# A change to a kernel

A Trainium2 kernel in Tile. Each change is traced through the code before it is run; then its result is given, and at the end why.

## The inputs

The reference program's inputs, by name, type and shape:

~~~text
L0_attn_x: float32 [2, 2048, 256]
L0_attn_w_attn: float32 [256, 768]
L0_attn_w_proj: float32 [256, 256]
L0_attn_lambda_q1: float32 [8]
L0_attn_lambda_q2: float32 [8]
L0_attn_lambda_k1: float32 [8]
L0_attn_lambda_k2: float32 [8]
L0_attn_gamma: float32 [16]
L0_ffn_gate_w: float32 [8, 256]
L0_ffn_beta: float32 [8]
L0_ffn_gate_proj_w: float32 [8, 256, 512]
L0_ffn_up_proj_w: float32 [8, 256, 512]
L0_ffn_down_proj_w: float32 [8, 512, 256]
L0_ffn_shared_gate_w: float32 [1, 256, 512]
L0_ffn_shared_up_w: float32 [1, 256, 512]
L0_ffn_shared_down_w: float32 [1, 512, 256]
L1_attn_in_proj_w: float32 [1024, 256]
L1_attn_conv_w: float32 [512, 1, 4]
L1_attn_conv_b: float32 [512]
L1_attn_x_proj_w: float32 [48, 512]
L1_attn_dt_proj_w: float32 [512, 16]
L1_attn_dt_proj_b: float32 [512]
L1_attn_A_log: float32 [512, 16]
L1_attn_D_skip: float32 [512]
L1_attn_out_proj_w: float32 [256, 512]
L1_ffn_k0: bool [512, 1024]
L1_ffn_k1: bool [1024, 1024]
L1_ffn_k2: bool [1024, 256]
L1_ffn_s0: float32 []
L1_ffn_s1: float32 []
L1_ffn_s2: float32 []
~~~

## The kernel

This version passes the check below.

~~~python
import math
from contextlib import ExitStack
import concourse.bass as bass
import concourse.tile as tile
from concourse import mybir
from concourse.masks import make_identity
from concourse._compat import with_exitstack
F32 = mybir.dt.float32
F32R = mybir.dt.float32r
BF16 = mybir.dt.bfloat16
U8 = mybir.dt.uint8
AF = mybir.ActivationFunctionType
ALU = mybir.AluOpType
AX = mybir.AxisListType
PSUM = bass.MemoryType.PSUM
DRAM = bass.MemoryType.DRAM
P = 128
EPS = 1e-5
LAMBDA_INIT = 0.8 - 0.6 * math.exp(-0.3 * (1 - 1))
MASKED = -(2.0**100)
def new(pool, shape, name, dtype=F32, **kw):
    return pool.tile(shape, dtype, name=name, tag=name, **kw)
def interleave(*sequences):
    order = []
    for k, steps in enumerate(sequences):
        n = len(steps)
        order += [((i + 0.5) / n, k, step) for i, step in enumerate(steps)]
    for _, _, step in sorted(order, key=lambda x: x[:2]):
        step()
@with_exitstack
def block_kernel(ctx: ExitStack, tc: tile.TileContext, t: dict, out: bass.AP):
    nc = tc.nc
    x = t["L0_attn_x"]
    B, S, C = x.shape
    NT = B * S
    NTILE = NT // P
    NBLK = NT // 512
    KC = C // P
    x_t = x.flatten_outer_dims().rearrange("(n p) c -> p n c", p=P)
    out_t = out.flatten_outer_dims().rearrange("(n p) c -> p n c", p=P)
    const = ctx.enter_context(tc.tile_pool(name="const", bufs=1))
    ident = new(const, [P, P], "ident")
    make_identity(nc, ident)
    eps = new(const, [P, 1], "eps")
    nc.gpsimd.memset(eps, EPS)
    accp = ctx.enter_context(tc.tile_pool(name="acc", bufs=1))
    acc = new(accp, [P, NTILE, C], "acc")
    for n in range(NBLK):
        eng = nc.sync if n % 2 == 0 else nc.scalar
        eng.dma_start(acc[:, 4 * n : 4 * n + 4, :], x_t[:, 4 * n : 4 * n + 4, :])
    stat = ctx.enter_context(tc.tile_pool(name="stat", bufs=1))
    mv = new(stat, [P, NTILE, 2], "mv")
    rstd = new(stat, [P, NTILE], "rstd")
    work = ctx.enter_context(tc.tile_pool(name="work", bufs=3))
    def layernorm_stats(n0, n1):
        for n in range(n0, n1):
            st = new(work, [P, nc.vector.BN_STATS_DIM], "bnst")
            nc.vector.bn_stats(st, acc[:, n, :])
            nc.vector.bn_aggr(mv[:, n, :], st)
        nc.scalar.activation(rstd[:, n0:n1], mv[:, n0:n1, 1], AF.Sqrt, bias=eps)
        nc.vector.reciprocal(rstd[:, n0:n1], rstd[:, n0:n1])
    def normalised_transpose(blk, dst, psum_pool, tag):
        xns = []
        for i in range(4):
            n = 4 * blk + i
            xn = new(work, [P, C], "xn", bufs=4)
            nc.vector.tensor_scalar(
                xn, acc[:, n, :], mv[:, n, 0:1], rstd[:, n : n + 1], ALU.subtract, ALU.mult
            )
            xns.append(xn)
        for k in range(KC):
            tp = new(psum_pool, [P, 512], tag)
            for i in range(4):
                nc.tensor.transpose(tp[:, i * P : (i + 1) * P], xns[i][:, k * P : (k + 1) * P], ident)
            if k % 2 == 0:
                nc.scalar.copy(dst[:, k, :], tp)
            else:
                nc.vector.tensor_copy(dst[:, k, :], tp)
    layer0 = ExitStack()
    xp = layer0.enter_context(tc.tile_pool(name="xnT", bufs=1))
    xnT = new(xp, [P, KC, NT], "xnT")
    with tc.tile_pool(name="ps_ln", bufs=4, space=PSUM) as ps:
        step = NTILE // 4
        for q in range(4):
            layernorm_stats(q * step, (q + 1) * step)
            for blk in range(q * step // 4, (q + 1) * step // 4):
                normalised_transpose(blk, xnT[:, :, blk * 512 : (blk + 1) * 512], ps, "tp")
    attention(tc, t, x, acc, xnT, ident, eps)
    w1p = ctx.enter_context(tc.tile_pool(name="w1", bufs=1, side="right"))
    w1 = load_layer1(tc, t, w1p)
    experts(tc, t, acc, xnT)
    layer0.close()
    step = NTILE // 4
    for q in range(4):
        layernorm_stats(q * step, (q + 1) * step)
    layer1(tc, t, B, S, acc, ident, w1, normalised_transpose, out_t)
def attention(tc, t, x, acc, xnT, ident, eps):
    nc = tc.nc
    B, S, C = x.shape
    KC = C // P
    NS = S // P
    NTB = S // 512
    HD = 8
    NG = C // (4 * HD)
    NH = NG * 2
    DV = 2 * HD
    NRING = 11
    R = 4 * HD
    with ExitStack() as ctx:
        wp = ctx.enter_context(tc.tile_pool(name="at_w", bufs=1))
        wqk = new(wp, [P, KC, 2 * C], "wqk")
        wv = new(wp, [P, KC, C], "wv")
        wo = new(wp, [P, KC, C], "wo")
        w_attn = t["L0_attn_w_attn"].rearrange("(k p) e -> p k e", p=P)
        nc.sync.dma_start(wqk, w_attn[:, :, : 2 * C])
        nc.scalar.dma_start(wv, w_attn[:, :, 2 * C :])
        nc.scalar.dma_start(wo, t["L0_attn_w_proj"].rearrange("(k p) e -> p k e", p=P))
        with tc.tile_pool(name="at_wl", bufs=1) as wl:
            gam = new(wl, [P, 1], "gam")
            nc.sync.dma_start(gam, t["gamma_rows"])
            for k in range(KC):
                nc.vector.tensor_scalar(
                    wo[:, k, :], wo[:, k, :], gam, 1.0 - LAMBDA_INIT, ALU.mult, ALU.mult
                )
            lv = new(wl, [P, 4, HD], "lv")
            for i, name in enumerate(("q1", "k1", "q2", "k2")):
                nc.sync.dma_start(lv[:, i, :], t[f"L0_attn_lambda_{name}"].partition_broadcast(P))
            lp = new(wl, [P, 2, HD], "lp")
            nc.vector.tensor_tensor(lp, lv[:, 0::2, :], lv[:, 1::2, :], ALU.mult)
            ls = new(wl, [P, 2], "ls")
            nc.vector.tensor_reduce(ls, lp, AX.X, ALU.add)
            nc.scalar.activation(ls, ls, AF.Exp)
            neglam = new(wp, [P, 1], "neglam")
            nc.vector.tensor_tensor(neglam, ls[:, 1:2], ls[:, 0:1], ALU.subtract)
            nc.vector.tensor_scalar(neglam, neglam, LAMBDA_INIT, None, ALU.subtract)
        identb = new(wp, [P, P], "identb", BF16)
        nc.vector.tensor_copy(identb, ident)
        mask_ts = new(wp, [P, P], "mask_ts", BF16)
        nc.gpsimd.memset(mask_ts, 0.0)
        nc.gpsimd.affine_select(
            out=mask_ts,
            in_=mask_ts,
            compare_op=ALU.is_ge,
            fill=MASKED,
            base=0,
            pattern=[[-1, P]],
            channel_multiplier=1,
        )
        kcs, qsts = [], []
        for i in range(NRING):
            kc = new(wp, [P, 2, 512], f"kc{i}", F32R)
            for r in (R, 64 + R):
                (nc.gpsimd if i % 2 else nc.vector).memset(kc[r : r + 1].bitcast(F32), 1.0)
            kcs.append(kc)
        for i in range(4):
            qsts.append(new(wp, [P, 2, 512], f"qst{i}", F32R))
        dp = ctx.enter_context(tc.tile_pool(name="at_d", bufs=1, space=DRAM))
        sp = ctx.enter_context(tc.tile_pool(name="at_s", bufs=2))
        ps1 = ctx.enter_context(tc.tile_pool(name="at_ps1", bufs=2, space=PSUM))
        ps2 = ctx.enter_context(tc.tile_pool(name="at_ps2", bufs=3, space=PSUM))
        psa = ctx.enter_context(tc.tile_pool(name="at_psa", bufs=1, space=PSUM))
        av = new(psa, [P, 512], "av")
        nc.vector.memset(av, 0.0)
        scratch = {
            (n, b): new(dp, [2 * NH, *dims, S], f"{n}d{b}")
            for n, dims in (("q", (HD, 2)), ("k", (2, HD)))
            for b in range(B)
        }
        def project_qk(b, T):
            cols = slice(b * S + T * 512, b * S + (T + 1) * 512)
            heads = P // HD
            def one(n, e):
                scale = 1.0 / HD if n == "q" else 1.0
                off = C if n == "k" else 0
                pt = new(ps1, [P, 2, 512], "s1")[:, 0]
                for k in range(KC):
                    nc.tensor.matmul(
                        pt,
                        wqk[:, k, off + e * P : off + (e + 1) * P],
                        xnT[:, k, cols],
                        start=(k == 0),
                        stop=(k == KC - 1),
                    )
                parts = new(sp, [P, 2, 512], "parts", F32R)
                nc.scalar.activation(parts[:, 0], pt, AF.Copy, scale=scale)
                nc.vector.scalar_tensor_tensor(
                    parts[:, 1], pt, scale, parts[:, 0].bitcast(F32), ALU.mult, ALU.subtract
                )
                dst = scratch[n, b][e * heads : (e + 1) * heads, :, :, T * 512 : (T + 1) * 512]
                for part in range(2):
                    d = dst[:, :, part] if n == "q" else dst[:, part]
                    nc.sync.dma_start(d, parts[:, part].bitcast(F32))
            return [lambda n=n, e=e: one(n, e) for e in range(KC) for n in "kq"]
        vas = {}
        def project_v(b, T):
            def one(i):
                if i == 0:
                    vas[b, T] = new(sp, [P, 4, NH, DV + 1], "va", bufs=NTB + 1)
                    nc.gpsimd.memset(vas[b, T][:, :, :, DV : DV + 1], 1.0)
                n = b * NS + 4 * T + i
                pt = new(ps1, [P, 2, 512], "s1")[:, 0]
                for k in range(KC):
                    nc.tensor.matmul(
                        pt[:, :C],
                        xnT[:, k, n * P : (n + 1) * P],
                        wv[:, k, :],
                        start=(k == 0),
                        stop=(k == KC - 1),
                    )
                nc.scalar.copy(
                    vas[b, T][:, i, :, 0:DV], pt[:, :C].rearrange("p (h d) -> p h d", d=DV)
                )
            return [lambda i=i: one(i) for i in range(4)]
        def load(grp):
            b, T, g = grp["b"], grp["T"], grp["g"]
            for c in grp["k"] + [grp["q"]]:
                for u, last in users[id(c)]:
                    assert u["at"] >= grp["at"] or u.get("through", -1) >= last
            for j in range(4):
                pair, r = j // 2, 64 * (j % 2)
                kd, qd = scratch["k", b][4 * g + j], scratch["q", b][4 * g + j]
                qd = qd[..., T * 512 : (T + 1) * 512].rearrange("d c n -> (d c) n")
                nc.sync.dma_start(
                    grp["q"][r : r + R, pair].bitcast(F32),
                    qd[None].to_broadcast([2, 2 * HD, 512]),
                )
                kd = kd.rearrange("a d n -> (a d) n")[:, None]
                for ch in range(T + 1):
                    nc.sync.dma_start(
                        grp["k"][ch][r : r + R, pair].bitcast(F32),
                        kd[:, :, ch * 512 : (ch + 1) * 512].to_broadcast([2 * HD, 2, 512]),
                    )
            grp["mpart"] = new(sp, [P, 4, 4, NTB], "mpart")
        def first_pass(grp):
            T = grp["T"]
            def scores(tt, ch, pair):
                last = ch == T
                width = (tt + 1) * P if last else 512
                pt = new(ps1, [P, 2, 512], "s1")
                for i in range(2):
                    r = 64 * i
                    nc.tensor.matmul(
                        pt[:, i, :width],
                        grp["q"][r : r + R, pair, tt * P : (tt + 1) * P],
                        grp["k"][ch][r : r + R, pair, :width],
                        start=True,
                        stop=not last,
                    )
                if last:
                    for i in range(2):
                        nc.tensor.matmul(
                            pt[:, i, tt * P : width], identb, mask_ts, start=False, stop=True
                        )
                nc.vector.tensor_reduce(
                    grp["mpart"][:, tt, 2 * pair : 2 * pair + 2, ch : ch + 1],
                    pt[:, :, :width],
                    AX.X,
                    ALU.max,
                )
            def reduce():
                grp["mneg"] = new(sp, [P, 4, 4], "mneg")
                nc.vector.tensor_reduce(
                    grp["mneg"], grp["mpart"][:, :, :, : T + 1], AX.X, ALU.max, negate=True
                )
            def turn():
                pt = new(ps1, [P, 2, 512], "s1")[:, 0]
                for tt in range(4):
                    nc.tensor.matmul(
                        pt[0:4, tt * P : (tt + 1) * P],
                        grp["mneg"][:, tt, :],
                        ident,
                        start=True,
                        stop=True,
                    )
                mrow = new(sp, [4, 512], "mrow", F32R)
                nc.scalar.copy(mrow, pt[0:4])
                for j in range(4):
                    r = 64 * (j % 2) + R
                    nc.sync.dma_start(
                        grp["q"][r : r + 1, j // 2].bitcast(F32), mrow[j : j + 1].bitcast(F32)
                    )
            steps = [
                lambda tt=tt, ch=ch, pair=pair: scores(tt, ch, pair)
                for ch in range(T + 1)
                for tt in range(4)
                for pair in range(2)
            ]
            return steps + [reduce, turn]
        def second_pass(grp):
            b, T, g = grp["b"], grp["T"], grp["g"]
            nst = 4 * T + 4
            def score(st, j):
                lo = max(0, st - 4 * T) * P
                if (g, st, j) == (0, 0, 0):
                    grp["out"]["ao"] = new(sp, [P, 4, NH, DV], "ao")
                if j == 0:
                    grp[st] = new(sp, [P, 4, 512], "pr")
                pr = grp[st]
                r, pair = 64 * (j % 2), j // 2
                pt = new(ps2, [P, 512], "s2")
                nc.tensor.matmul(
                    pt[:, lo:],
                    grp["k"][st // 4][r : r + R + 1, pair, (st % 4) * P : (st % 4 + 1) * P],
                    grp["q"][r : r + R + 1, pair, lo:],
                    start=True,
                    stop=True,
                )
                nc.scalar.activation(pr[:, j, lo:], pt[:, lo:], AF.Exp)
                if st >= 4 * T:
                    block = pr[:, j, lo : lo + P]
                    nc.gpsimd.affine_select(
                        out=block,
                        in_=block,
                        compare_op=ALU.is_ge,
                        fill=0.0,
                        base=0,
                        pattern=[[1, P]],
                        channel_multiplier=-1,
                    )
            def values(st):
                lo = max(0, st - 4 * T) * P
                pr = grp.pop(st)
                grp["through"] = st
                for j in range(4):
                    nc.tensor.matmul(
                        av[32 * j : 32 * j + DV + 1, lo:],
                        vas[b, st // 4][:, st % 4, 2 * g + j // 2, :],
                        pr[:, j, lo:],
                        start=(st == 0),
                        stop=(st == nst - 1),
                    )
            def copy():
                grp["avs"] = new(sp, [P, 512], "avs")
                nc.scalar.copy(grp["avs"], av)
            def turn():
                pt = new(ps1, [P, 2, 512], "s1")[:, 0]
                for tt in range(4):
                    nc.tensor.transpose(
                        pt[:, tt * P : (tt + 1) * P], grp["avs"][:, tt * P : (tt + 1) * P], ident
                    )
                pt = pt.rearrange("p (t j d) -> p t j d", t=4, j=4)
                r = new(sp, [P, 4, 4, 1], "r")
                nc.vector.reciprocal(r, pt[:, :, :, DV : DV + 1])
                nc.vector.tensor_scalar(r[:, :, 1::2, :], r[:, :, 1::2, :], neglam, None, ALU.mult)
                n = new(sp, [P, 4, 4, DV], "n")
                nc.vector.tensor_tensor(
                    n, pt[:, :, :, 0:DV], r.to_broadcast([P, 4, 4, DV]), ALU.mult
                )
                nc.gpsimd.tensor_tensor(
                    grp["out"]["ao"][:, :, 2 * g : 2 * g + 2, :], n[:, :, 0::2, :], n[:, :, 1::2, :], ALU.add
                )
            return nst, score, values, copy, turn
        def project_out(b, T, out):
            def scale():
                ao = out["ao"]
                sq = new(sp, [P, 4 * NH, DV], "sq", bufs=1)
                a = ao.rearrange("p n h d -> p (n h) d")
                nc.gpsimd.tensor_tensor(sq, a, a, ALU.mult)
                ms = new(sp, [P, 4 * NH], "ms", bufs=1)
                nc.vector.tensor_reduce(ms, sq, AX.X, ALU.add)
                nc.scalar.activation(ms, ms, AF.Sqrt, bias=eps, scale=1.0 / DV)
                nc.vector.reciprocal(ms, ms)
                nc.gpsimd.tensor_tensor(
                    a, a, ms[:, :, None].to_broadcast([P, 4 * NH, DV]), ALU.mult
                )
            oTs = {}
            def turn(i):
                pt = new(ps1, [P, 2, 512], "s1")
                for k in range(KC):
                    nc.tensor.transpose(
                        pt[:, 0, k * P : (k + 1) * P],
                        out["ao"][:, i].rearrange("p h d -> p (h d)")[:, k * P : (k + 1) * P],
                        ident,
                    )
                oTs[i] = new(sp, [P, KC * P], "oT")
                nc.scalar.copy(oTs[i], pt[:, 0, : KC * P])
            def project(i):
                pt = new(ps1, [P, 2, 512], "s1")[:, 0]
                for k in range(KC):
                    nc.tensor.matmul(
                        pt[:, :C],
                        oTs[i][:, k * P : (k + 1) * P],
                        wo[:, k, :],
                        start=(k == 0),
                        stop=(k == KC - 1),
                    )
                n = b * NS + 4 * T + i
                nc.vector.tensor_tensor(acc[:, n, :], acc[:, n, :], pt[:, :C], ALU.add)
            steps = [scale]
            for i in range(4):
                steps += [lambda i=i: turn(i), lambda i=i: project(i)]
            return steps
        LEAD, FETCH = 3, 2
        groups, at = [], 0
        for b in range(B):
            for T in range(NTB):
                for g in range(NG):
                    groups.append(dict(b=b, T=T, g=g, at=at, n=4 * T + 4))
                    at += 4 * T + 4
        users = {}
        beside = []
        def place(begin, end, steps):
            for i, step in enumerate(steps):
                beside.append((begin + (end - begin) * (i + 0.5) / len(steps), len(beside), step))
        ring = 0
        for i, grp in enumerate(groups):
            end = grp["at"] - LEAD
            begin = groups[i - 1]["at"] - LEAD if i else end - grp["n"]
            grp["q"] = qsts[i % 4]
            grp["k"] = [kcs[(ring + c) % NRING] for c in range(grp["T"] + 1)]
            ring += grp["T"] + 1
            for c, tile_ in enumerate(grp["k"]):
                users.setdefault(id(tile_), []).append((grp, 4 * c + 3))
            users.setdefault(id(grp["q"]), []).append((grp, grp["n"] - 1))
            place(begin - FETCH, begin - FETCH, [lambda grp=grp: load(grp)])
            place(begin, end, first_pass(grp))
            if grp["g"] == 0:
                b, T = grp["b"], grp["T"]
                grp["out"] = {}
                before = project_qk(b, T) + project_v(b, T)
                place(begin - FETCH - 2 - 2 * len(before), begin - FETCH - 2, before)
            else:
                grp["out"] = groups[i - 1]["out"]
            if grp["g"] == NG - 1:
                end = grp["at"] + grp["n"]
                place(end + 5, end + 14, project_out(grp["b"], grp["T"], grp["out"]))
        beside.sort(key=lambda x: x[:2])
        def until(time):
            while beside and beside[0][0] <= time:
                beside.pop(0)[2]()
        with tc.manual_schedule(engines={mybir.EngineType.PE}):
            tail = None
            for grp in groups:
                nst, score, values, copy, turn = second_pass(grp)
                for st in range(nst):
                    t0 = grp["at"] + st
                    until(t0)
                    score(st, 0)
                    until(t0 + 0.25)
                    score(st, 1)
                    score(st, 2)
                    if st:
                        values(st - 1)
                    elif tail is not None:
                        tail[0]()
                    if st == 1 and tail is not None:
                        tail[1]()
                        tail = None
                    score(st, 3)
                    until(t0 + 0.75)
                def last(values=values, copy=copy, nst=nst):
                    values(nst - 1)
                    copy()
                tail = last, turn
            tail[0]()
            tail[1]()
            until(math.inf)
def experts(tc, t, acc, xnT):
    nc = tc.nc
    KC, NT = xnT.shape[1], xnT.shape[2]
    NTILE, NBLK = NT // P, NT // 512
    E, C, M = t["L0_ffn_gate_proj_w"].shape
    MC = M // P
    with ExitStack() as ctx:
        rp = ctx.enter_context(tc.tile_pool(name="ex_r", bufs=1))
        wp = ctx.enter_context(tc.tile_pool(name="ex_w", bufs=2))
        hp = ctx.enter_context(tc.tile_pool(name="ex_h", bufs=2))
        ps = ctx.enter_context(tc.tile_pool(name="ex_ps", bufs=2, space=PSUM))
        def load(e):
            if e < E:
                srcs = [t[f"L0_ffn_{n}_proj_w"][e] for n in ("gate", "up", "down")]
            else:
                srcs = [t[f"L0_ffn_shared_{n}_w"][0] for n in ("gate", "up", "down")]
            wg = new(wp, [P, KC, M], "wg")
            wu = new(wp, [P, KC, M], "wu")
            wd = new(wp, [P, MC, C], "wd")
            for w, src in zip((wg, wu, wd), srcs):
                nc.sync.dma_start(w, src.rearrange("(k p) m -> p k m", p=P))
            return wg, wu, wd
        gw = new(rp, [P, KC, E], "gw")
        nc.sync.dma_start(gw, t["gate_wT"].rearrange("(k p) e -> p k e", p=P))
        beta = new(rp, [P, E], "beta")
        nc.sync.dma_start(beta, t["L0_ffn_beta"].partition_broadcast(P))
        loaded = load(0)
        pl = new(ps, [P, NTILE, E], "g")
        for n in range(NTILE):
            for k in range(KC):
                nc.tensor.matmul(
                    pl[:, n, :],
                    xnT[:, k, n * P : (n + 1) * P],
                    gw[:, k, :],
                    start=(k == 0),
                    stop=(k == KC - 1),
                )
        lb = new(rp, [P, NTILE, E], "lb")
        nc.vector.tensor_tensor(lb, pl, beta[:, None, :].to_broadcast([P, NTILE, E]), ALU.add)
        cw = new(rp, [P, NTILE, E], "cw")
        nc.scalar.activation(cw, pl, AF.Sigmoid)
        rank = new(rp, [P, NTILE, E], "rank")
        nc.vector.memset(rank, 0.0)
        for e in range(E):
            before = new(rp, [P, NTILE, E], "before", bufs=2)
            nc.vector.tensor_tensor(
                before[:, :, : e + 1],
                lb[:, :, e : e + 1].to_broadcast([P, NTILE, e + 1]),
                lb[:, :, : e + 1],
                ALU.is_gt,
            )
            if e + 1 < E:
                nc.vector.tensor_tensor(
                    before[:, :, e + 1 :],
                    lb[:, :, e : e + 1].to_broadcast([P, NTILE, E - e - 1]),
                    lb[:, :, e + 1 :],
                    ALU.is_ge,
                )
            nc.vector.tensor_tensor(rank, rank, before, ALU.add)
        nc.vector.scalar_tensor_tensor(cw, rank, 2.0, cw, ALU.is_lt, ALU.mult)
        def up(blk, wg, wu):
            cols = slice(blk * 512, (blk + 1) * 512)
            hT = new(hp, [P, MC, 512], "hT")
            for m in range(MC):
                pg = new(ps, [P, 512], "g")
                pu = new(ps, [P, 512], "u")
                for pt, w in ((pg, wg), (pu, wu)):
                    for k in range(KC):
                        nc.tensor.matmul(
                            pt,
                            w[:, k, m * P : (m + 1) * P],
                            xnT[:, k, cols],
                            start=(k == 0),
                            stop=(k == KC - 1),
                        )
                sg = new(hp, [P, 512], "sg", bufs=3)
                nc.scalar.activation(sg, pg, AF.Silu)
                nc.vector.tensor_tensor(hT[:, m, :], sg, pu, ALU.mult)
            return hT
        def down(e, blk, hT, wd):
            for i in range(4):
                n = 4 * blk + i
                po = new(ps, [P, C], "o", bufs=3)
                for m in range(MC):
                    nc.tensor.matmul(
                        po,
                        hT[:, m, i * P : (i + 1) * P],
                        wd[:, m, :],
                        start=(m == 0),
                        stop=(m == MC - 1),
                    )
                if e < E:
                    nc.vector.scalar_tensor_tensor(
                        acc[:, n, :], po, cw[:, n, e : e + 1], acc[:, n, :], ALU.mult, ALU.add
                    )
                else:
                    nc.vector.tensor_tensor(acc[:, n, :], acc[:, n, :], po, ALU.add)
        behind = None
        for e in range(E + 1):
            wg, wu, wd = loaded
            for blk in range(NBLK):
                hT = up(blk, wg, wu)
                if behind is not None:
                    down(*behind)
                behind = (e, blk, hT, wd)
                if blk == 0 and e < E:
                    loaded = load(e + 1)
        down(*behind)
def load_layer1(tc, t, pool):
    nc = tc.nc
    DI, N = t["L1_attn_A_log"].shape
    C = t["in_projT"].shape[0]
    R = t["dt_projT"].shape[0]
    KC, DC = C // P, DI // P
    F = t["L1_ffn_k1"].shape[0]
    FC = F // P
    w = {}
    w["in"] = new(pool, [P, KC, 2 * DI], "w_in")
    nc.sync.dma_start(w["in"], t["in_projT"].rearrange("(k p) e -> p k e", p=P))
    w["xp"] = new(pool, [P, DC, R + 2 * N], "w_xp")
    nc.sync.dma_start(w["xp"], t["x_projT"].rearrange("(k p) e -> p k e", p=P))
    w["dt"] = new(pool, [R, DI], "w_dt")
    nc.sync.dma_start(w["dt"], t["dt_projT"])
    w["out"] = new(pool, [P, DC, C], "w_out")
    nc.sync.dma_start(w["out"], t["out_projT"].rearrange("(k p) e -> p k e", p=P))
    w["conv"] = new(pool, [P, DC, 4], "w_conv")
    nc.sync.dma_start(w["conv"], t["L1_attn_conv_w"].rearrange("(k p) o j -> p k (o j)", p=P))
    for name, src in (("conv_b", "conv_b"), ("dt_b", "dt_proj_b"), ("D", "D_skip")):
        w[name] = new(pool, [P, DC, 1], f"w_{name}")
        nc.sync.dma_start(w[name], t[f"L1_attn_{src}"].rearrange("(k p o) -> p k o", p=P, o=1))
    w["A"] = new(pool, [P, DC, N], "w_A")
    nc.sync.dma_start(w["A"], t["L1_attn_A_log"].rearrange("(k p) s -> p k s", p=P))
    nc.scalar.activation(w["A"], w["A"], AF.Exp)
    nc.vector.tensor_scalar(w["A"], w["A"], -1.0, None, ALU.mult)
    w["s"] = new(pool, [P, 3], "w_s")
    for i in range(3):
        nc.sync.dma_start(w["s"][:, i : i + 1], t[f"L1_ffn_s{i}"].partition_broadcast(P))
    nc.vector.tensor_scalar(w["s"][:, 0:2], w["s"][:, 0:2], 2.0, None, ALU.mult)
    w["f0"] = new(pool, [P, KC, F], "w_f0")
    w["f1"] = new(pool, [P, FC, F], "w_f1")
    w["f2"] = new(pool, [P, FC, C], "w_f2")
    with tc.tile_pool(name="bits", bufs=2) as bp:
        b0 = new(bp, [P, 2 * KC, F], "b0", U8, bufs=1)
        nc.scalar.dma_start(b0, t["L1_ffn_k0"].rearrange("(k p) f -> p k f", p=P))
        for k in range(KC):
            nc.vector.tensor_tensor(w["f0"][:, k, :], b0[:, k, :], b0[:, KC + k, :], ALU.subtract)
            nc.gpsimd.tensor_scalar(w["f0"][:, k, :], w["f0"][:, k, :], 2.0, 0.0, ALU.mult, ALU.add)
        for name, src in (("f1", "L1_ffn_k1"), ("f2", "L1_ffn_k2")):
            n = w[name].shape[2]
            bits = t[src].rearrange("(k p) f -> p k f", p=P)
            for h in range(0, FC, 4):
                b1 = new(bp, [P, 4, n], f"b{name}", U8)
                nc.scalar.dma_start(b1, bits[:, h : h + 4, :])
                nc.gpsimd.tensor_scalar(
                    w[name][:, h : h + 4, :], b1, 2.0, -1.0, ALU.mult, ALU.add
                )
    return w
def layer1(tc, t, B, S, acc, ident, w, normalised_transpose, out_t):
    nc = tc.nc
    DI, N = t["L1_attn_A_log"].shape
    R = t["dt_projT"].shape[0]
    C = acc.shape[2]
    KC, DC = C // P, DI // P
    F = w["f1"].shape[2]
    FC = F // P
    L = 512
    NSEG = S // L
    with ExitStack() as ctx:
        xp = ctx.enter_context(tc.tile_pool(name="l1_x", bufs=1))
        hp = ctx.enter_context(tc.tile_pool(name="l1_h", bufs=2))
        bp = ctx.enter_context(tc.tile_pool(name="l1_b", bufs=3))
        fp = ctx.enter_context(tc.tile_pool(name="l1_f", bufs=1))
        dp = ctx.enter_context(tc.tile_pool(name="l1_d", bufs=2, space=DRAM))
        psy = ctx.enter_context(tc.tile_pool(name="l1_psy", bufs=1, space=PSUM))
        psf = ctx.enter_context(tc.tile_pool(name="l1_psf", bufs=2, space=PSUM))
        psm = ctx.enter_context(tc.tile_pool(name="l1_psm", bufs=2, space=PSUM))
        def sign_network(seg, xT):
            steps = []
            for half in range(2):
                cols = slice(half * 256, half * 256 + 256)
                h = {}
                def layer(src, dst, wname, nk, m, s, cols=None):
                    if m == 0:
                        h[dst] = new(fp, [P, FC, 256], dst)
                    pt = new(psf, [P, 256], "f")
                    for k in range(nk):
                        rhs = src[:, k, cols] if src is not None else h["h1"][:, k, :]
                        nc.tensor.matmul(
                            pt,
                            w[wname][:, k, m * P : (m + 1) * P],
                            rhs,
                            start=(k == 0),
                            stop=(k == nk - 1),
                        )
                    nc.scalar.activation(h[dst][:, m, :], pt, AF.Relu, scale=w["s"][:, s : s + 1])
                def last(i, half=half):
                    pt = new(psf, [P, 256], "f")
                    for k in range(FC):
                        nc.tensor.matmul(
                            pt,
                            h["h2"][:, k, i * P : (i + 1) * P],
                            w["f2"][:, k, :],
                            start=(k == 0),
                            stop=(k == FC - 1),
                        )
                    n = 4 * seg + 2 * half + i
                    nc.vector.scalar_tensor_tensor(
                        acc[:, n, :], pt, w["s"][:, 2:3], acc[:, n, :], ALU.mult, ALU.add
                    )
                steps += [
                    lambda m=m, c=cols, f=layer: f(xT, "h1", "f0", KC, m, 0, c) for m in range(FC)
                ]
                steps += [lambda m=m, f=layer: f(None, "h2", "f1", FC, m, 1) for m in range(FC)]
                steps += [lambda i=i, f=last: f(i) for i in range(2)]
            return steps
        carry = state = None
        for seg in range(B * NSEG):
            first = seg % NSEG == 0
            xT = new(xp, [P, KC, L], "xT")
            normalised_transpose(seg, xT, psm, "m")
            xc = new(xp, [P, DC, L + 3], "xc")
            if first:
                nc.gpsimd.memset(xc[:, :, 0:3], 0.0)
            else:
                nc.gpsimd.tensor_copy(xc[:, :, 0:3], carry)
            xs = new(xp, [P, DC, L], "xs")
            zs = new(xp, [P, DC, L], "zs")
            for c in range(2 * DC):
                pt = new(psm, [P, L], "m")
                for k in range(KC):
                    nc.tensor.matmul(
                        pt, w["in"][:, k, c * P : (c + 1) * P], xT[:, k, :],
                        start=(k == 0), stop=(k == KC - 1),
                    )
                if c < DC:
                    nc.scalar.copy(xc[:, c, 3:], pt)
                    nc.vector.tensor_scalar(
                        xs[:, c, :], xc[:, c, 0:L], w["conv"][:, c, 0:1], None, ALU.mult
                    )
                    for j in range(1, 4):
                        nc.vector.scalar_tensor_tensor(
                            xs[:, c, :], xc[:, c, j : j + L], w["conv"][:, c, j : j + 1],
                            xs[:, c, :], ALU.mult, ALU.add,
                        )
                    nc.scalar.activation(xs[:, c, :], xs[:, c, :], AF.Silu, bias=w["conv_b"][:, c, :])
                else:
                    nc.scalar.activation(zs[:, c - DC, :], pt, AF.Silu)
            carry = new(bp, [P, DC, 3], "carry")
            nc.gpsimd.tensor_copy(carry, xc[:, :, L:])
            pt = new(psm, [P, L], "m")
            for c in range(DC):
                nc.tensor.matmul(
                    pt[: R + 2 * N, :], w["xp"][:, c, :], xs[:, c, :],
                    start=(c == 0), stop=(c == DC - 1),
                )
            xd = new(xp, [R + 2 * N, L], "xd")
            nc.vector.tensor_copy(xd, pt[: R + 2 * N, :])
            bc = new(dp, [2, N, L], "bc")
            nc.sync.dma_start(bc.rearrange("o s l -> (o s) l"), xd[R:, :])
            dt = new(xp, [P, DC, L], "dt")
            dtx = new(xp, [P, DC, L], "dtx")
            for c0 in range(0, DC, 2):
                e = new(hp, [P, 2, L], "a")
                e1 = new(hp, [P, 2, L], "u")
                lg = new(hp, [P, 2, L], "h")
                for i in range(2):
                    c = c0 + i
                    pt = new(psm, [P, L], "m")
                    nc.tensor.matmul(
                        pt, w["dt"][:, c * P : (c + 1) * P], xd[0:R, :], start=True, stop=True
                    )
                    nc.scalar.activation(e[:, i, :], pt, AF.Abs, bias=w["dt_b"][:, c, :])
                    nc.vector.tensor_scalar(
                        dt[:, c, :], pt, w["dt_b"][:, c, :], 0.0, ALU.add, ALU.max
                    )
                nc.scalar.activation(e, e, AF.Exp, scale=-1.0)
                nc.gpsimd.tensor_scalar(e1, e, 1.0, 1.0, ALU.mult, ALU.add)
                nc.scalar.activation(lg, e1, AF.Ln)
                nc.vector.scalar_tensor_tensor(e1, e1, 1.0, e, ALU.subtract, ALU.subtract)
                d = dt[:, c0 : c0 + 2, :]
                nc.gpsimd.tensor_tensor(d, d, lg, ALU.add)
                nc.gpsimd.tensor_tensor(d, d, e1, ALU.subtract)
                nc.gpsimd.tensor_tensor(dtx[:, c0 : c0 + 2, :], d, xs[:, c0 : c0 + 2, :], ALU.mult)
            old, state = state, new(bp, [P, DC, N], "state", bufs=2)
            py = new(psy, [P, DC, L], "y")
            pending = []
            fill = sign_network(seg, xT)
            filled, total = 0, N * DC // 2
            def accumulate(s, c0, hc):
                for i in range(2):
                    nc.tensor.matmul(
                        py[:, c0 + i, :], ident, hc[:, i, :], start=(s == 0), stop=(s == N - 1)
                    )
            for s in range(N):
                bcs = new(bp, [P, 2, L], "bcs")
                nc.sync.dma_start(bcs, bc[:, s, :].partition_broadcast(P))
                for c0 in range(0, DC, 2):
                    a = new(hp, [P, 2, L], "a")
                    u = new(hp, [P, 2, L], "u")
                    h = new(hp, [P, 2, L], "h")
                    nc.gpsimd.tensor_tensor(
                        u, dtx[:, c0 : c0 + 2, :], bcs[:, 0:1, :].to_broadcast([P, 2, L]), ALU.mult
                    )
                    for i in range(2):
                        c = c0 + i
                        nc.scalar.activation(
                            a[:, i, :], dt[:, c, :], AF.Exp, scale=w["A"][:, c, s : s + 1]
                        )
                        nc.vector.tensor_tensor_scan(
                            h[:, i, :], a[:, i, :], u[:, i, :],
                            0.0 if first else old[:, c, s : s + 1], ALU.mult, ALU.add,
                        )
                    nc.gpsimd.tensor_copy(state[:, c0 : c0 + 2, s : s + 1], h[:, :, L - 1 : L])
                    nc.vector.tensor_tensor(
                        u, h, bcs[:, 1:2, :].to_broadcast([P, 2, L]), ALU.mult
                    )
                    if pending:
                        accumulate(*pending.pop(0))
                    pending.append((s, c0, u))
                    done = s * DC // 2 + c0 // 2 + 1
                    while filled < len(fill) * done // total:
                        fill[filled]()
                        filled += 1
            accumulate(*pending.pop(0))
            y = new(xp, [P, DC, L], "dtx")
            for c in range(DC):
                nc.vector.scalar_tensor_tensor(
                    y[:, c, :], xs[:, c, :], w["D"][:, c, :], py[:, c, :], ALU.mult, ALU.add
                )
                nc.gpsimd.tensor_tensor(y[:, c, :], y[:, c, :], zs[:, c, :], ALU.mult)
            for i in range(4):
                n = 4 * seg + i
                pt = new(psm, [P, L], "m")
                for c in range(DC):
                    nc.tensor.matmul(
                        pt[:, :C], y[:, c, i * P : (i + 1) * P], w["out"][:, c, :],
                        start=(c == 0), stop=(c == DC - 1),
                    )
                nc.vector.tensor_tensor(acc[:, n, :], acc[:, n, :], pt[:, :C], ALU.add)
            nc.sync.dma_start(
                out_t[:, 4 * seg : 4 * seg + 4, :], acc[:, 4 * seg : 4 * seg + 4, :]
            )
_AS_IS = [
    "L0_attn_x", "L0_attn_w_attn", "L0_attn_w_proj", "L0_attn_lambda_q1", "L0_attn_lambda_q2",
    "L0_attn_lambda_k1", "L0_attn_lambda_k2", "L0_ffn_beta", "L0_ffn_gate_proj_w",
    "L0_ffn_up_proj_w", "L0_ffn_down_proj_w", "L0_ffn_shared_gate_w", "L0_ffn_shared_up_w",
    "L0_ffn_shared_down_w", "L1_attn_conv_w", "L1_attn_conv_b", "L1_attn_dt_proj_b",
    "L1_attn_A_log", "L1_attn_D_skip",
]
_TRANSPOSED = {
    "gate_wT": "L0_ffn_gate_w",
    "in_projT": "L1_attn_in_proj_w",
    "x_projT": "L1_attn_x_proj_w",
    "dt_projT": "L1_attn_dt_proj_w",
    "out_projT": "L1_attn_out_proj_w",
}
def kernel(**inputs):
    import numpy as np
    import concourse.bacc as bacc
    from concourse.bass_utils import run_bass_kernel_spmd
    given = {k: np.asarray(v) for k, v in inputs.items()}
    laid = {k: given[k] for k in _AS_IS}
    for k, src in _TRANSPOSED.items():
        laid[k] = given[src].T
    laid["gamma_rows"] = np.tile(given["L0_attn_gamma"], 8).reshape(128, 1)
    for i in range(3):
        laid[f"L1_ffn_k{i}"] = given[f"L1_ffn_k{i}"]
        laid[f"L1_ffn_s{i}"] = given[f"L1_ffn_s{i}"].reshape(1)
    nc = bacc.Bacc("TRN2", target_bir_lowering=False, num_devices=1)
    arrays, args = {}, {}
    for k, a in laid.items():
        a = np.ascontiguousarray(a)
        arrays[f"in_{k}"] = a
        args[k] = nc.dram_tensor(
            f"in_{k}", a.shape, mybir.dt.from_np(a.dtype), kind="ExternalInput"
        ).ap()
    shape = given["L0_attn_x"].shape
    out = nc.dram_tensor("out", shape, F32, kind="ExternalOutput").ap()
    with tile.TileContext(nc) as tc:
        block_kernel(tc, args, out)
    r = run_bass_kernel_spmd(nc, [arrays], core_ids=[0])
    return r.results[0]["out"]
~~~

## The check

Each version is built for the chip and then run in the instruction-level simulator with its race detector on. The run must end, and the outputs must be finite and agree with the reference within bounds. A version can fail by a data race, a semaphore race, a deadlock, NaN or inf, wrong values, a read of memory that it has not written, or a refusal by the build. The simulator fills memory that was never written with NaN and refuses most reads of bytes that still belong to an earlier tile. Tile gives a tile its slot at its first write; tiles of one tag take their slots in the order in which the code first writes them, while other ready work may be reordered; a deadlock over slots is found when the kernel is built.

## Change 1, to the kernel above

~~~diff
--- before.py
+++ after.py
@@ -146,14 +146,25 @@
             pattern=[[-1, P]],
             channel_multiplier=1,
         )
+        halves = new(wp, [P, 2, 2, P], "halves", BF16)
+        for i, m in enumerate((identb, mask_ts)):
+            for half in range(2):
+                for head in range(2):
+                    nc.sync.dma_start(
+                        halves[64 * head : 64 * head + 64, i, half, :],
+                        m[64 * half : 64 * half + 64, :],
+                    )
         kcs, qsts = [], []
         for i in range(NRING):
             kc = new(wp, [P, 2, 512], f"kc{i}", F32R)
             for r in (R, 64 + R):
-                (nc.gpsimd if i % 2 else nc.vector).memset(kc[r : r + 1].bitcast(F32), 1.0)
+                (nc.gpsimd if i % 2 else nc.vector).memset(kc[r : r + 2].bitcast(F32), 1.0)
             kcs.append(kc)
         for i in range(4):
-            qsts.append(new(wp, [P, 2, 512], f"qst{i}", F32R))
+            qst = new(wp, [P, 2, 512], f"qst{i}", F32R)
+            for r in (R, 64 + R):
+                nc.gpsimd.memset(qst[r : r + 1].bitcast(F32), 0.0)
+            qsts.append(qst)
         dp = ctx.enter_context(tc.tile_pool(name="at_d", bufs=1, space=DRAM))
         sp = ctx.enter_context(tc.tile_pool(name="at_s", bufs=2))
         ps1 = ctx.enter_context(tc.tile_pool(name="at_ps1", bufs=2, space=PSUM))
@@ -233,24 +244,34 @@
             grp["mpart"] = new(sp, [P, 4, 4, NTB], "mpart")
         def first_pass(grp):
             T = grp["T"]
-            def scores(tt, ch, pair):
+            pts = {}
+            def scores(tt, ch, pair, i):
                 last = ch == T
                 width = (tt + 1) * P if last else 512
-                pt = new(ps1, [P, 2, 512], "s1")
-                for i in range(2):
-                    r = 64 * i
-                    nc.tensor.matmul(
-                        pt[:, i, :width],
-                        grp["q"][r : r + R, pair, tt * P : (tt + 1) * P],
-                        grp["k"][ch][r : r + R, pair, :width],
-                        start=True,
-                        stop=not last,
-                    )
+                if i:
+                    pts[pair] = new(ps1, [P, 2, 512], "s1")
+                pt = pts[pair]
+                r = 64 * i
+                nc.tensor.matmul(
+                    pt[:, i, :width],
+                    grp["q"][r : r + R + 1, pair, tt * P : (tt + 1) * P],
+                    grp["k"][ch][r : r + R + 1, pair, :width],
+                    start=True,
+                    stop=not last,
+                )
+                if i:
+                    return
                 if last:
-                    for i in range(2):
-                        nc.tensor.matmul(
-                            pt[:, i, tt * P : width], identb, mask_ts, start=False, stop=True
-                        )
+                    for half in range(2):
+                        for head in range(2):
+                            h = slice(64 * head, 64 * head + 64)
+                            nc.tensor.matmul(
+                                pt[:, head, tt * P : width],
+                                halves[h, 0, half, :],
+                                halves[h, 1, half, :],
+                                start=False,
+                                stop=half == 1,
+                            )
                 nc.vector.tensor_reduce(
                     grp["mpart"][:, tt, 2 * pair : 2 * pair + 2, ch : ch + 1],
                     pt[:, :, :width],
@@ -275,17 +296,18 @@
                 mrow = new(sp, [4, 512], "mrow", F32R)
                 nc.scalar.copy(mrow, pt[0:4])
                 for j in range(4):
-                    r = 64 * (j % 2) + R
+                    r = 64 * (j % 2) + R + 1
                     nc.sync.dma_start(
                         grp["q"][r : r + 1, j // 2].bitcast(F32), mrow[j : j + 1].bitcast(F32)
                     )
             steps = [
-                lambda tt=tt, ch=ch, pair=pair: scores(tt, ch, pair)
+                lambda tt=tt, ch=ch, pair=pair, i=i: scores(tt, ch, pair, i)
                 for ch in range(T + 1)
                 for tt in range(4)
                 for pair in range(2)
+                for i in (1, 0)
             ]
-            return steps + [reduce, turn]
+            return steps, [reduce, turn]
         def second_pass(grp):
             b, T, g = grp["b"], grp["T"], grp["g"]
             nst = 4 * T + 4
@@ -300,8 +322,8 @@
                 pt = new(ps2, [P, 512], "s2")
                 nc.tensor.matmul(
                     pt[:, lo:],
-                    grp["k"][st // 4][r : r + R + 1, pair, (st % 4) * P : (st % 4 + 1) * P],
-                    grp["q"][r : r + R + 1, pair, lo:],
+                    grp["k"][st // 4][r : r + R + 2, pair, (st % 4) * P : (st % 4 + 1) * P],
+                    grp["q"][r : r + R + 2, pair, lo:],
                     start=True,
                     stop=True,
                 )
@@ -330,7 +352,7 @@
                         stop=(st == nst - 1),
                     )
             def copy():
-                grp["avs"] = new(sp, [P, 512], "avs")
+                grp["avs"] = new(sp, [P, 512], "avs", bufs=1)
                 nc.scalar.copy(grp["avs"], av)
             def turn():
                 pt = new(ps1, [P, 2, 512], "s1")[:, 0]
@@ -401,7 +423,7 @@
         beside = []
         def place(begin, end, steps):
             for i, step in enumerate(steps):
-                beside.append((begin + (end - begin) * (i + 0.5) / len(steps), len(beside), step))
+                beside.append((begin + (end - begin) * i / len(steps), len(beside), step))
         ring = 0
         for i, grp in enumerate(groups):
             end = grp["at"] - LEAD
@@ -413,7 +435,9 @@
                 users.setdefault(id(tile_), []).append((grp, 4 * c + 3))
             users.setdefault(id(grp["q"]), []).append((grp, grp["n"] - 1))
             place(begin - FETCH, begin - FETCH, [lambda grp=grp: load(grp)])
-            place(begin, end, first_pass(grp))
+            steps, turned = first_pass(grp)
+            place(begin, end, steps)
+            place(end - 0.01, end + 0.5, turned)
             if grp["g"] == 0:
                 b, T = grp["b"], grp["T"]
                 grp["out"] = {}
@@ -433,21 +457,17 @@
             for grp in groups:
                 nst, score, values, copy, turn = second_pass(grp)
                 for st in range(nst):
-                    t0 = grp["at"] + st
-                    until(t0)
-                    score(st, 0)
-                    until(t0 + 0.25)
-                    score(st, 1)
-                    score(st, 2)
-                    if st:
-                        values(st - 1)
-                    elif tail is not None:
-                        tail[0]()
-                    if st == 1 and tail is not None:
-                        tail[1]()
-                        tail = None
-                    score(st, 3)
-                    until(t0 + 0.75)
+                    for j in range(4):
+                        until(grp["at"] + st + j / 4 + 0.01)
+                        score(st, j)
+                        if j == 2:
+                            if st:
+                                values(st - 1)
+                            elif tail is not None:
+                                tail[0]()
+                        if (st, j) == (1, 2) and tail is not None:
+                            tail[1]()
+                            tail = None
                 def last(values=values, copy=copy, nst=nst):
                     values(nst - 1)
                     copy()
~~~

### Trace

**1. The diff, hunk by hunk.**
- `halves`, [P,2,2,P] BF16 in `at_w`: eight SBUF-to-SBUF DMAs copy 64-row halves of `identb` and `mask_ts` to partitions 0-63 and 64-127.
- `kc` memsets cover two rows (32-33, 96-97). `qst` gets zero in rows 32 and 96.
- `scores` takes `i`. The call with i=1 makes the `s1` tile; the call with i=0 finishes it, masks and reduces. K becomes 33, and the mask matmuls have K=64.
- `mrow` goes to rows 33 and 97. `first_pass` returns two lists.
- `score` reads 34 rows.
- `avs` has `bufs=1`.
- `place` loses its half-step offset; `reduce` and `turn` are placed separately.
- The main loop calls `until` before every score.

**2. `halves`.** For `head` 0 or 1, partition 64*head+p holds row 64*half+p of each source. With half=0, lhsT is identity rows 0-63 and rhs is mask rows 0-63; half=1 adds rows 64-127. The sum is the full mask, with one nonzero product per element. The DMAs keep dtype BF16 and index each tile with partitions in dim 0. Their sources are tiles written by `tensor_copy` and `affine_select`, so the dependencies are visible. All eight [64,128] blocks are filled.

**3. Constant rows.** Could the first pass read an unwritten row? It reads q and k rows r..r+32. `load` writes r..r+31, both pairs. Row r+32 is 0.0 in q (`nc.gpsimd.memset(qst[r : r + 1]...`) and 1.0 in k, so it contributes 0. The second pass reads r..r+33: row 32 gives 0*1 and row 33 gives the negated maximum times 1. `kc[r : r + 2]` supplies the latter 1.0, and `r = 64 * (j % 2) + R + 1` supplies q's row. Nothing later overwrites rows 32 or 96. The scores and exponent shift equal the old ones.

**4. PSUM placement of the split scores.** A [P,2,512] F32 tile is two banks. Index 0 is written only from SBUF rows starting at 0, and index 1 only from rows starting at 64. K=33 occupies a 64-row tile, and the masks use the same halves (`h = slice(64 * head, ...)`). The Trainium skill's PSUM page warns about different row tiles writing one bank; here each bank of an open tile sees one row tile. Second-pass scores use `s2` banks. The 8 banks stay 4+3+1.

Does `start=False` for the mask find its bits? The score wrote columns 0..width of that bank with start=True. A start clears only its own bank, so interposed matmuls elsewhere leave those bits set. For tt=1, width=256 and the mask adds at columns 128-255. For tt=3 it adds at 384-511. The reduction comes after both heads. On a chunk that is not last, both scores stop at once and no mask is needed.

**5. Slots of `s1`: can an open tile block PE?** PE order is manual. X opens at i=1 and its reduction needs the later i=0. With C=256 (implied by the sign-network output shape), KC=2, NG=8 and `before` has 8 steps. Take T=0 in block-relative time. A group's scores begin at 5, spaced 4/16=0.25: X at 5 and its finish at 5.25. A `before` step for T=1 also falls at 5 (25-20), giving tile Y. The previous group's `turn` falls at 5-0.01+0.255=5.245, giving tile Z. The order is X, Y, Z, finish X, with two slots.

Y's readers are an ACT activation and a DVE subtraction, neither of which needs X's reduction. Y therefore frees its slot and Z can take it, since slots come from a free pool. Under strict rotation Z would wait for X and hang, but allocation is from free slots. `parts` has two buffers, freed by DMAs that also do not need X.

**6. Can two score tiles be open at once?** That would leave no free slot. Group i's scores occupy [begin,end), and group i+1 begins at end. The last step lies one spacing before end: 0.25 for equal T, 0.125 for T=1 after T=0, and 1 for T=0 after T=3 if S=2048. So all scores precede `reduce` at end-0.01, and i=0 closes every tile before the next opens. At most one tile stays open. Interposed `project_out` and `before` tiles at time 7 of a second batch each close in their own step. The tail's `turn` at (1,2) likewise has DVE readers independent of X.

**7. `reduce` and `turn`.** `mneg` is written after all `mpart` columns, at end-0.01, and read at end+0.245. The next group's second buffer covers overlap. The q row is ready in program order at `at`-2.755, before score(0,0) at `at`. Does the row write touch a first-pass read? Row 33 is outside rows 0-32.

**8. Ring assertion in `load`.** `place(begin - FETCH, begin - FETCH, ...)` gives the same time under either formula. An integer time is popped before score(st,0) by `until(at+st+0.01)`, exactly as `until(t0)` did. `values(st-1)` still runs after score(st,2), so `through` has the same value at each load. The assertion sees the old state.

**9. `before` and `project_out` shifts.** `before` steps are 2 apart and move one unit earlier: the last is at begin-6, the load at begin-2. Scratch is written first. `va` has NTB+1 slots; for (1,1) its first write is near block time 13, after the old batch's final values near 0.5. `project_out` starts at end+5, after the tail's `turn` at about end+1.5, so `ao` is complete.

**10. `avs` with one buffer.** `copy` of group i runs at st=0 of group i+1, and its `turn` at (1,2). The next copy comes at least 4 steps after the first. PE issues the transposes first, so the wait for release is satisfiable. The final `tail[0](); tail[1]()` is also in order.

**11. Space and legality.** `halves` adds 1 KiB per partition and `avs` gives back 2 KiB. New memsets start at partitions 32 and 96. Matmul operands start at 0 or 64, with K 33, 34 or 64. F32R bytes written through an F32 bitcast get the same treatment as the existing `kc` rows. GpSimd touches only SBUF.

**12. Weighing.** No fault is established. The riskiest new access is the `s1` tile left open between i=1 and i=0; it closes because `for i in (1, 0)` keeps only one open and interposed tiles can reuse the other slot. The new q row is closed by its zero memset. The forecast is a pass, with a slot deadlock the main residual risk.

Verdict before the run: it passes the check (chance of passing: 84 in 100).

### Result

The version passed the check. It also gave the right result on a Trainium2 chip.

## Why change 1 passed

A near version failed with a data race:

~~~text
PsumBankConflict: PSUM bank conflict (core 0): PE WRITE(s1_520) and the earlier PE WRITE(s1_520) both use PSUM bank 3, partitions 0-31, and nothing orders them: the earlier instruction is PE instruction #86 and engine PE is only synchronized with PE instructions through #78. PSUM collision: two Tensor Engine matmuls from different row tiles (stationary operands at SBUF partitions 64 and 0, tiling mode 64x128) write the same PSUM bank quadrant (partitions 0-127 and 0-127) without ordering. The PE array runs different row tiles of one tiling mode concurrently; on trn2 this is NRT error 1004 (PSUM_COLLISION) at 4 or more fp32 columns per matmul and silently wrong sums at 1-2 columns.
[cut]
~~~

From that version to this one:

~~~diff
--- before.py
+++ after.py
@@ -147,4 +147,12 @@
             channel_multiplier=1,
         )
+        halves = new(wp, [P, 2, 2, P], "halves", BF16)
+        for i, m in enumerate((identb, mask_ts)):
+            for half in range(2):
+                for head in range(2):
+                    nc.sync.dma_start(
+                        halves[64 * head : 64 * head + 64, i, half, :],
+                        m[64 * half : 64 * half + 64, :],
+                    )
         kcs, qsts = [], []
         for i in range(NRING):
@@ -255,13 +263,13 @@
                     return
                 if last:
-                    for turn in range(2):
-                        for half in range(2):
-                            h = slice(64 * half, 64 * half + 64)
+                    for half in range(2):
+                        for head in range(2):
+                            h = slice(64 * head, 64 * head + 64)
                             nc.tensor.matmul(
-                                pt[:, half ^ turn, tt * P : width],
-                                identb[h],
-                                mask_ts[h],
+                                pt[:, head, tt * P : width],
+                                halves[h, 0, half, :],
+                                halves[h, 1, half, :],
                                 start=False,
-                                stop=turn == 1,
+                                stop=half == 1,
                             )
                 nc.vector.tensor_reduce(
@@ -345,5 +353,5 @@
                     )
             def copy():
-                grp["avs"] = new(sp, [P, 512], "avs")
+                grp["avs"] = new(sp, [P, 512], "avs", bufs=1)
                 nc.scalar.copy(grp["avs"], av)
             def turn():
~~~

The easiest place to break is the split mask sum. Each open `s1` tile spans two PSUM banks, one per head, and each head's mask takes two K=64 matmuls. In the near version, `pt[:, half ^ turn, ...]` is paired with `identb[h]` and `mask_ts[h]`, where `h` starts at 64*half. With turn=0, half=1 writes index 1 from partitions 64-127; with turn=1, half=0 writes index 1 from partitions 0-63. The message reports this kind of pair: stationary operands at partitions 64 and 0, tiling mode 64x128, both writing bank 3 with no ordering. These two adjacent index-1 writes are the likely pair, since the message does not map its instructions to source lines.

The passing version derives both bank and rows from `head`: `pt[:, head, ...]` with `h = slice(64 * head, 64 * head + 64)`. `halves` makes this possible by copying both source halves to each partition half. The score matmul obeys the same pairing through `r = 64 * i` and `pt[:, i, :width]`, so each bank of an open score tile sees one row tile. The Trainium skill's PSUM page and the message both give the deciding rule: TensorE writes from different row tiles of one tiling mode must not share a bank and quadrant unordered. The skill's TensorE page says that matmuls start and complete in program order, but also that row tiles run concurrently; program order is therefore no protection here.

The trace in hindsight. The forecast was right. Step 4 decided it by matching index 0 to rows from 0 and index 1 to rows from 64, for scores and masks alike.

Step 2 is false where it says "one nonzero product per element": masked elements have one nonzero product, and the others have none. The sum is still exact.

The recounts hold: X at 5, Y at 5, Z at 5.245 and the finish at 5.25; spacings 0.25, 0.125 and 1; last `before` at begin-6; 1 KiB added and 2 KiB returned. The build settles the doubt about an open `s1` slot. The separate chip result supports the PSUM placement there.

To carry over. When K=128 matmuls are split into 64-row halves, list for every accumulating write its operand start partition and its PSUM bank. Both halves of one sum that accumulate in one PSUM bank must come from the same row tile, or be ordered by more than their place in the TensorE stream.
